# A change to a kernel

A Trainium2 kernel in raw Bass. Each change is traced through the code before it is run; then its result is given, and at the end why.

## The inputs

The reference program's inputs, by name, type and shape:

~~~text
x: float32 [16, 128, 256]
ctx_2048: float32 [16, 128, 256]
L0_attn_wq: float32 [256, 256]
L0_attn_wk: float32 [256, 256]
L0_attn_wv: float32 [256, 256]
L0_attn_wo: float32 [256, 256]
L0_attn_bern_u: float32 [1, 16]
L0_ffn_router_w: float32 [32, 256]
L0_ffn_e_bias: float32 [32]
L0_ffn_W_gate: float32 [32, 256, 128]
L0_ffn_W_up: float32 [32, 256, 128]
L0_ffn_W_down: float32 [32, 128, 256]
L0_ffn_shared_gate: float32 [256, 256]
L0_ffn_shared_up: float32 [256, 256]
L0_ffn_shared_down: float32 [256, 256]
L1_attn_W_key: float32 [64, 256]
L1_attn_W_value: float32 [64, 256]
L1_attn_W_output: float32 [256, 64]
L1_attn_W_shift: float32 [256, 256]
L1_attn_gate: float32 [256]
L1_attn_time_decay: float32 [64]
L1_attn_time_first: float32 [64]
L1_attn_ln_gamma: float32 [256]
L1_attn_ln_beta: float32 [256]
L1_ffn_router_w: float32 [256, 8]
L1_ffn_gate_up_w: float32 [8, 256, 256]
L1_ffn_down_w: float32 [8, 128, 256]
L1_ffn_shared_gate_w: float32 [256, 128]
L1_ffn_shared_up_w: float32 [256, 128]
L1_ffn_shared_down_w: float32 [128, 256]
~~~

## The kernel

This version passes the check below. Parts that the changes do not touch are left out, as marked.

~~~python
from contextlib import ExitStack
import concourse.bass as bass
from concourse import mybir
F32 = mybir.dt.float32
I32 = mybir.dt.int32
U32 = mybir.dt.uint32
ALU = mybir.AluOpType
ACT = mybir.ActivationFunctionType
AX = mybir.AxisListType
NB, T, D = 16, 128, 256
KT = D // 128
EPS = 1e-5
# ... lines 13 to 20 left out
CONST_AT, CONST_COLS = {}, 0
# ... lines 22 to 68 left out
EX1, TOP1, I1 = 8, 2, 128
EXS = EX1 + 1
REGION1 = NB * T + T
TILES1 = NB * TOP1 + EX1 - 1
ROWS1 = EX1 * REGION1 + (EX1 - 1) * T
ROW1 = D + 1
def await_count(eng, sem, count):
    if isinstance(count, int) and count <= 0:
        return
    eng.wait_ge(sem, count)
# ... lines 79 to 86 left out
        self.sem, self.base, self.n = sem, 0, 0
    def did(self, ins):
        ins.then_inc(self.sem, 1)
        self.n += 1
# ... lines 91 to 94 left out
def pipeline(eng, step, head, unroll, last_phase, count=None, per_step=0, total=NB,
             past=0, per_turn=None, begun=0, between=None):
# ... lines 97 to 114 left out
        count.base, count.n = base + turns * n0, 0
# ... lines 116 to 119 left out
def decoder_kernel(nc, A, out):
    with ExitStack() as ctx:
        def keep(name, shape, dt=F32):
            return ctx.enter_context(nc.sbuf_tensor(name, shape, dt))
        def sem(name):
            return ctx.enter_context(nc.semaphore(name))
        bank = ctx.enter_context(nc.psum_tensor("bank", [128, 8, 512], F32))
# ... lines 127 to 130 left out
        rstd = keep("rstd", [128, NB])
# ... lines 132 to 134 left out
        def table(name, rows=128):
            at, width = CONST_AT[name]
            return const[0:rows, at:at + width]
# ... lines 138 to 144 left out
        dve_chain, act_chain = Count(sem("dve_done")), Count(sem("act_done"))
# ... lines 146 to 157 left out
        c_e = keep("c_e", [128, 2, 2, 4, 2 * D])
# ... lines 159 to 161 left out
        c_sq = c_q1[:, 0].rearrange("p o m -> p (o m)")
# ... lines 163 to 169 stand in the diff
            "sT_in_psum", "e_ready", "vT_ready", "pv_done", "inv_ready", "att_ready", "h_ready", "sqc_ready",
# ... lines 171 to 173 left out
        def sb(name, shape, dt=F32):
            return scope.enter_context(nc.sbuf_tensor(name, shape, dt))
# ... lines 176 to 182 left out
        ones = table("ones")
# ... lines 184 to 203 left out
        a_vp = sb("a_vp", [NK0, H0, 32])
# ... lines 205 to 234 left out
        wgu = sb("wgu", [128, EXS, KT, 2 * I0])
# ... lines 236 to 244 left out
        RG = 4
# ... lines 246 to 252 left out
        r_top = sb("r_top", [128, RG, 8])
        r_topi = sb("r_topi", [128, RG, 8], U32)
# ... lines 255 to 284 left out
        slots_zero, y_zero, y_used = sem("slots_zero"), sem("y_zero"), sem("y_used")
# ... lines 286 to 320 left out
        (f_loaded, f_pe, f_h_ready, f_hT_in_psum, f_hT_ready, f_shift_in_psum, f_xs_ready, f_var_ready,
         f_rstd_ready, f_z_ready, f_zT_in_psum, f_zT_ready, f_kv_in_psum, f_k_ready, f_wkvx_ready,
         f_state_ready, f_out_in_psum, f_gate_exp, f_setup) = (sem(x) for x in (
             "f_loaded", "f_pe", "f_h_ready", "f_hT_in_psum", "f_hT_ready", "f_shift_in_psum",
             "f_xs_ready", "f_var_ready", "f_rstd_ready", "f_z_ready", "f_zT_in_psum", "f_zT_ready",
# ... lines 326 to 353 stand in the diff
        o_y = both[:, 0:NB * TOP1 * D].rearrange("p (b k d) -> p b k d", b=NB, k=TOP1)
        l_sig = m_sig[:, :, :].rearrange("p a b -> p (a b)")
        l_hid = [r_t[:, :, :, :].rearrange("p a b c -> p (a b c)"), m_wdn[:, :, :].rearrange("p a b -> p (a b)")]
# ... lines 357 to 362 left out
        xp1_dram = nc.dram_tensor("xp1_dram", (ROWS1, ROW1), F32).ap()
# ... lines 364 to 374 left out
        def stats(dve, count, b, ready=None, way=0):
# ... lines 376 to 379 left out
        def stats_part(dve, count, b, part, ready=None, way=0):
# ... lines 381 to 389 left out
        def pool_rstd(pool, b, done, stats_of=None, ready=None):
            await_count(pool, stats_of or stats_ready, done + b + 1)
# ... lines 392 to 476 left out
        def attn_scalar(act):
            nc.scalar.preload_act_table_set("natural_log_exp_and_others")
            count = act_chain
            def step(n, u, uses):
# ... lines 481 to 492 left out
                if live(n, 0):
# ... lines 494 to 496 left out
                    nc.scalar.copy(a_hT[:, p0], src).then_inc(a_hT_ready, 1)
                    nc.scalar.copy(a_hTk[:, p0, :, 0:SINK], src[:, :, 0:SINK]).then_inc(a_hT_ready, 1)
                    nc.scalar.copy(a_hTk[:, p0, :, SINK:NK0], src[:, :, REC0:T]).then_inc(a_hT_ready, 1)
                if live(n, 3):
                    act.wait_ge(a_s_shifted, n - 2)
                    nc.scalar.activation(a_p[:, p1], a_p[:, p1], ACT.Exp,
                                         scale=HD0 ** -0.5).then_inc(a_p_ready, 1)
                if live(n, 1):
                    act.wait_ge(a_qkv_in_psum, n)
                    await_count(act, a_vp_ready, 2 * (n - VBUF))
                    nc.scalar.copy(a_v[:, (u - 1) % VBUF, :], bank[0:NK0, 2, 0:D]).then_inc(a_v_ready, 1)
                if live(n, 5):
# ... lines 509 to 512 left out
                    nc.scalar.activation(a_inv[:, :], a_inv[:, :], ACT.Exp,
                                         scale=-1.0).then_inc(a_inv_ready, 1)
            pipeline(act, step, 8, 4, 5, count, 1)
        def attn_vector(dve):
            count = dve_chain
            def step(n, u, uses):
# ... lines 519 to 525 left out
                if live(n, 0):
                    dve.wait_ge(rstd_ready, n + 1)
                    await_count(dve, a_hT_in_psum, n - 1)
                    nc.vector.tensor_scalar(a_h[:, p0, :], x_sb[:, n, :], moments[:, n, 0:1],
                                            rstd[:, bass.ds(n, 1)], ALU.subtract, ALU.mult).then_inc(a_h_ready, 1)
# ... lines 531 to 553 left out
                if live(n, 3):
# ... lines 555 to 559 left out
                    nc.vector.tensor_tensor(
                        a_p[:, p1].rearrange("p (b h) k -> p b h k", b=4), s_bank,
                        a_max[:, :].rearrange("p (b h) -> p b h", b=4).unsqueeze(3)
                        .to_broadcast([128, 4, 4, NK0]), ALU.subtract).then_inc(a_s_shifted, 1)
# ... lines 564 to 581 left out
                if live(n, 1):
# ... lines 583 to 587 left out
                    half = HD0 // 2
# ... lines 589 to 593 left out
                    count.did(nc.vector.tensor_tensor(
                        a_cos[:, :].rearrange("p (h c) -> p h c", h=heads), raw,
                        rope_cos.unsqueeze(1).to_broadcast([128, heads, HD0]), ALU.mult))
                    count.sync(dve)
                    nc.vector.tensor_tensor(a_qk[:, p1, :], a_cos[:, :], a_rot[:, :],
                                            ALU.add).then_inc(a_qk_ready, 1)
# ... lines 600 to 606 stand in the diff
                        nc.vector.tensor_tensor(
                            a_vp[:, :, :].rearrange("p (j o) c -> p j o c", o=2)[
# ... lines 609 to 655 left out
        def cross0_tensor(pe, done):
# ... lines 657 to 716 left out
            pe.wait_ge(pad_ready, 3)
            for t in range(NB + 3):
# ... lines 719 to 722 left out
                if t >= 3:
                    pe.wait_ge(S["vT_ready"], 2 * (t - 2))
                    pe.wait_ge(S["e_ready"], HX * (t - 3) + 4)
                    if t == 3:
                        pe.wait_ge(x_ready, done)
# ... lines 728 to 741 left out
        def exps(act, b, c, banks, par, scale):
            for j in range(4):
# ... lines 744 to 746 left out
                nc.scalar.activation(c_e[:, b % 2, par, j, :], bank[:, banks[j], :], ACT.Exp,
                                     scale=scale).then_inc(cross["e_ready"], 1)
# ... lines 749 to 752 left out
        def inverse(act):
            act_chain.sync(act)
            nc.scalar.activation(c_inv[:, :], c_inv[:, :], ACT.Exp, scale=-1.0).then_inc(cross["inv_ready"], 1)
        def cross0_scalar(act):
            S = cross
            for t in range(NB + 4):
                if t >= 4:
                    inverse_log(act, t - 4, 0)
                if 1 <= t <= NB:
                    act.wait_ge(S["mT_in_psum"], t)
                    await_count(act, S["q1_ready"], t - 1)
# ... lines 764 to 769 stand in the diff
        def attend(dve, b, c, pv, done):
            dve.wait_ge(cross["inv_ready"], c + 1)
            await_count(dve, x_ready, done + b)
            nc.vector.tensor_tensor(c_att[:, :], bank[:, pv, 0:D], c_inv[:, :],
                                    ALU.mult).then_inc(cross["att_ready"], 1)
        def cross0_vector(dve, done):
            S, count = cross, dve_chain
            def row_max(t, par, j):
                dve.wait_ge(S["s_in_psum"], HX * t + 4 * par + j + 1)
                if par == 0 and j == 0:
                    dve.wait_ge(pad_ready, 3)
                    await_count(dve, S["mT_in_psum"], t - 1)
                at = parity_rows(par, j)
# ... lines 783 to 786 left out
            for t in range(NB + 4):
                b = t - 4
                for par in range(2):
                    for j in range(4):
# ... lines 791 to 794 left out
                        if b >= 0 and par == 1 and j < 3:
                            if j == 0:
                                dve.wait_ge(x_ready, done + b + 1)
# ... lines 798 to 813 left out
        def cross0_prepare(pool, b):
# ... lines 815 to 819 left out
            for par in range(2):
                nc.gpsimd.tensor_scalar(
                    c_k[:, b % 4, par, :], c_ctx[:, b % 2, :], table("parity")[:, par:par + 1],
                    table("one_row")[:, par:par + 1], ALU.mult, ALU.add).then_inc(S["k_ready"], 1)
# ... lines 824 to 836 left out
        def cross0_gpsimd(pool, rdone):
            S = cross
            for t in range(NB + 5):
                if 1 <= t <= NB:
# ... lines 841 to 843 left out
                    nc.gpsimd.tensor_tensor(
                        c_q1[:, (t - 1) % 2].rearrange("p o m -> p (o m)"),
                        c_qm[:, (t - 1) % 2].rearrange("p o m -> p (o m)"), c_mx[:, :],
                        ALU.subtract).then_inc(S["q1_ready"], 1)
# ... lines 848 to 886 left out
        def cross1_tensor(pe, done):
            S = cross
            def scores_T(t, par):
# ... lines 890 to 893 left out
                for half in range(2):
                    for j in range(4):
# ... lines 896 to 906 left out
                        mm = nc.tensor.matmul(
                            bank[:, ring1(t, 5 * par + j), half * D:half * D + D],
                            head_rows(c_kn[:, b % 2, half * 128:half * 128 + 128], j),
                            head_rows(c_qn[:, b % 2, par, :], j), start=True, stop=True,
                            tile_position=(32 * j, 0))
                        if half == 1:
                            mm.then_inc(S["sT_in_psum"], 1)
            pe.wait_ge(f_xs_ready, NB)
            pe.wait_ge(f_wkvx_ready, NB)
# ... lines 916 to 922 stand in the diff
                    scores_T(t, 0)
                if t < NB:
# ... lines 925 to 927 left out
                    nc.tensor.matmul(bank[:, ring1(t, 4), :], table("group_ones"), c_sq[:, :],
                                     start=True, stop=True).then_inc(S["ss_in_psum"], 1)
                if 3 <= t < NB + 3:
                    pe.wait_ge(S["vT_ready"], 2 * (NB + t - 2))
                    pe.wait_ge(S["e_ready"], HX * (NB + t - 3) + 4)
                    if t == 3:
                        pe.wait_ge(x_ready, done)
# ... lines 935 to 963 stand in the diff
                    act.wait_ge(S["ss_ready"], t)
# ... lines 965 to 967 left out
                if 1 <= t <= NB:
                    count.sync(act)
                    nc.scalar.activation(c_ss[:, :], c_ss[:, :], ACT.Exp,
                                         scale=-0.5).then_inc(S["inv_norm"], 1)
# ... lines 972 to 975 left out
                if 7 <= t < NB + 7:
# ... lines 977 to 989 stand in the diff
                    await_count(dve, S["unit_ready"], 3 * (t - 1))
                    nc.vector.tensor_scalar(
                        c_h[:, t % 2, :], x_sb[:, t, :], moments[:, t, 0:1], rstd[:, t:t + 1],
                        ALU.subtract, ALU.mult).then_inc(S["h_ready"], 1)
# ... lines 994 to 997 left out
                if 1 <= t <= NB:
# ... lines 999 to 1003 left out
                    for par in range(2):
                        nc.vector.scalar_tensor_tensor(
                            c_qn[:, p1, par, :], c_h[:, p1, :], table("parity")[:, par:par + 1],
# ... lines 1007 to 1011 left out
                                            ALU.max).then_inc(S["ss_ready"], 1)
# ... lines 1013 to 1037 stand in the diff
                    nc.gpsimd.tensor_copy(rows1[:, :, :, D], table("back_to1").rearrange("p (b k) -> p b k", k=TOP1)
                                          ).then_inc(back_to_ready, 1)
# ... lines 1040 to 1049 left out
                    residual(pool, t - 4, NB + t - 4)
                if 2 <= t < NB + 2:
# ... lines 1052 to 1061 stand in the diff
                    load_context(sp, t, NB + t, (cross["unit_ready"], 3 * (t - 1)))
                if t >= 1:
                    load_contextT(sp, t - 1, NB + t - 1)
        def shared_tensor(pe, done):
            def step(n, u, uses):
# ... lines 1067 to 1094 left out
                if live(n, 2):
                    pe.wait_ge(m_hidT_ready, n - 1)
                    await_count(pe, x_ready, done + n - 2)
# ... lines 1098 to 1105 left out
                    nc.tensor.matmul(rank, table("before"), r_chosen[:, :, :], start=True, stop=False)
# ... lines 1107 to 1116 left out
        def shared_scalar(act, done):
            def step(n, u, uses):
                if live(n, 1):
                    act.wait_ge(m_gu_in_psum, n)
                    await_count(act, m_hid_ready, n - 2)
                    nc.scalar.activation(m_sig[:, (u - 1) % 2, :], bank[:, SGU[(u - 1) % 2], 0:SH0],
                                         ACT.Sigmoid).then_inc(m_sig_ready, 1)
# ... lines 1124 to 1134 left out
                if live(n, 0):
                    act.wait_ge(m_logit_in_psum, n + 1)
                    await_count(act, r_taken, uses(RG, RG))
                    nc.scalar.activation(r_score[:, u % RG, :], bank[:, 1, 0:EX0],
                                         ACT.Sigmoid).then_inc(m_s_ready, 1)
# ... lines 1140 to 1142 left out
        def shared_vector(dve, done):
# ... lines 1144 to 1227 left out
            def step(n, u, uses):
                nonlocal experts
                if live(n, 0):
                    dve.wait_ge(rstd_ready, done + n + 1)
                    nc.vector.tensor_scalar(
                        rows[:, n, 0:D], x_sb[:, n, :], moments[:, n, 0:1],
                        rstd[:, bass.ds(n, 1)], ALU.subtract, ALU.mult).then_inc(m_h_ready, 1)
# ... lines 1235 to 1256 left out
            seq(nc.vector.memset(r_seen[:, :], 0.0))
# ... lines 1258 to 1264 stand in the diff
                    pool.wait_ge(m_slot_ready, b // RG + 1)
                    pool.wait_ge(m_h_ready, b + RG)
                for k in range(TOP0):
                    pool.indirect_dma_start(
                        out=xp_dram, out_offset=bass.IndirectOffsetOnAxis(ap=m_slot[:, b, k:k + 1], axis=0),
# ... lines 1270 to 1303 left out
        def expert_scalar(act):
            def step(n, u, uses):
# ... lines 1306 to 1310 left out
                if live(n, 2, EX0):
                    act.wait_ge(d_hidT_in_psum, n - 1)
                    await_count(act, d_y_in_psum, n - 3)
                    nc.scalar.copy(d_hidT[:, u % 2, :], bank[:, 2, 0:CAP]).then_inc(d_hidT_ready, 1)
                if live(n, 1, EX0):
                    act.wait_ge(d_gu_in_psum, n)
                    await_count(act, d_hid_ready, n - 1)
                    nc.scalar.activation(d_sig[:, :], bank[0:CAP, GU[(u - 1) % 2], 0:I0],
                                         ACT.Sigmoid).then_inc(d_sig_ready, 1)
# ... lines 1320 to 1432 left out
        def shift_scalar(act, done):
            count = act_chain
            def step(n, u, uses):
                p0, p1 = u % 2, (u - 1) % 2
                if live(n, 4):
# ... lines 1438 to 1440 left out
                    count.did(nc.scalar.activation(e, bank[0:NS, KV[p0], 0:T], ACT.Exp, bias=f_bias[:, 2:3],
                                                   scale=-1.0))
# ... lines 1443 to 1453 left out
                if live(n, 1):
# ... lines 1455 to 1457 left out
                    half = T // 2
                    nc.scalar.copy(f_hT[:, p1, :, 0:half], src[:, :, half:T]).then_inc(f_hT_ready, 1)
                    nc.scalar.copy(f_hT[:, p1, :, half:T], src[:, :, 0:half]).then_inc(f_hT_ready, 1)
            nc.scalar.preload_act_table_set("natural_log_exp_and_others")
            act.wait_ge(x_ready, done)
# ... lines 1463 to 1470 left out
            nc.scalar.activation(gate, gate, ACT.Exp, scale=-1.0).then_inc(f_gate_exp, 1)
# ... lines 1472 to 1474 left out
        def shift_vector(dve, done, rdone):
            count = dve_chain
            def step(n, u, uses):
                p0, p1 = u % 2, (u - 1) % 2
                if live(n, 3):
                    dve.wait_ge(f_rstd_ready, n - 2)
                    await_count(dve, f_zT_in_psum, n - 3)
                    nc.vector.tensor_scalar(
                        f_z[:, :], f_xs[:, p1, :], f_mom[:, p1, 0:1], f_rstd[:, p1:p1 + 1],
                        ALU.subtract, ALU.mult).then_inc(f_z_ready, 1)
                if live(n, 1):
                    dve.wait_ge(collect_rstd, n)
                    await_count(dve, f_hT_in_psum, n - 2)
                    nc.vector.tensor_scalar(
                        f_h[:, p1, :], x_sb[:, n - 1, :], moments[:, n - 1, 0:1],
                        rstd[:, bass.ds(n - 1, 1)], ALU.subtract, ALU.mult).then_inc(f_h_ready, 1)
# ... lines 1491 to 1524 left out
                if live(n, 5) and not live(n, 0):
                    dve.wait_ge(x_ready, done + n - 4)
                    stats(dve, count, n - 5)
                if live(n, 0):
                    dve.wait_ge(y_in[u % GB], 16 * uses(0, GB))
                    beside = live(n, 5)
                    for k in range(TOP0):
# ... lines 1532 to 1539 left out
                        if beside and k < 3:
                            if k == 0:
                                dve.wait_ge(x_ready, done + n - 4)
# ... lines 1543 to 1573 left out
                    pool_rstd(pool, n, 0, collect_stats, collect_rstd)
# ... lines 1575 to 1581 stand in the diff
        def route_logits(pe, r):
            pe.wait_ge(l_hT_ready, r + 1)
            for t in range(KT):
                mm = nc.tensor.matmul(bank[:, 3, D:D + EX1], l_hT[:, t, r, :], l_wr[:, t, :],
                                      start=(t == 0), stop=(t == KT - 1))
# ... lines 1587 to 1609 stand in the diff
            pe.wait_ge(l_hid_ready, g + 1)
            for q in range(2 * g, 2 * g + 2):
                await_count(pe, x_ready, done + 2 * (q - 1))
                for i in range(2):
                    b = 2 * (q % 2) + i
                    mm = nc.tensor.matmul(bank[:, (2, 5)[q % 2], i * D:i * D + D], l_hid[g % 2][:, b * T:b * T + T],
                                          wdn[:, EX1, :], start=True, stop=True)
                mm.then_inc(l_out_in_psum, 1)
        def keep_hT(act, r):
            act.wait_ge(l_hT_in_psum, r + 1)
            nc.scalar.copy(l_hT[:, :, r, :], bank[:, 3, 0:D].rearrange("p (t c) -> p t c", t=KT)
# ... lines 1621 to 1640 stand in the diff
            nc.vector.tensor_scalar(l_h[:, r % 2, :], x_sb[:, r, :], moments[:, r, 0:1], rstd[:, r:r + 1],
# ... lines 1642 to 1696 stand in the diff
            count.did(nc.vector.tensor_reduce(l_all[:, :], l_chosen[:, :, :].rearrange("p b e -> p e b"), AX.X,
# ... lines 1698 to 1707 stand in the diff
            else:
                ins.then_inc(l_seen_ready, 1)
        def shared_hidden(dve, g):
# ... lines 1711 to 1719 stand in the diff
            nc.vector.tensor_tensor(x_sb[:, 2 * q:2 * q + 2, :].rearrange("p b d -> p (b d)"), bank[:, (2, 5)[q % 2], :],
                                    x_sb[:, 2 * q:2 * q + 2, :].rearrange("p b d -> p (b d)"),
                                    ALU.add).then_inc(x_ready, 2)
        def plan_vector(dve):
            count = dve_chain
            tt, stt = nc.vector.tensor_tensor, nc.vector.scalar_tensor_tensor
# ... lines 1726 to 1734 stand in the diff
            seq(nc.vector.tensor_tensor_scan(l_tiles[:, 1, :], ones[:, 0:EX1], l_tiles[:, 0, :], 0.0,
                                             ALU.mult, ALU.add))
            seq(tt(l_past[:, :, :], table("tile").unsqueeze(2).to_broadcast([128, TILES1, EX1]),
                   l_tiles[:, 1, :].unsqueeze(1).to_broadcast([128, TILES1, EX1]), ALU.is_ge))
            seq(nc.vector.tensor_reduce(l_of[:, 0, :], l_past[:, :, :], AX.X, ALU.add))
            nc.vector.tensor_copy(l_expert[:, :], l_of[:, 0, :]).then_inc(l_plan_ready, 1)
            seq(tt(l_past[:, :, :], l_past[:, :, :],
                   l_tiles[:, 0, :].unsqueeze(1).to_broadcast([128, TILES1, EX1]), ALU.mult))
            seq(nc.vector.tensor_reduce(l_of[:, 1, :], l_past[:, :, :], AX.X, ALU.add))
            seq(stt(l_of[:, 1, :], l_of[:, 1, :], -float(T), table("tile_row"), ALU.mult, ALU.add))
# ... lines 1745 to 1751 stand in the diff
                    expert[n] = pe.value_load(l_expert[0:1, n:n + 1], min_val=0, max_val=EX1)
# ... lines 1753 to 1782 left out
        def tile_scalar(act):
            for n in range(TILES1 + 3):
# ... lines 1785 to 1790 left out
                if live(n, 1, TILES1):
                    act.wait_ge(d_gu_in_psum, c)
                    act.wait_ge(d_hid_ready, c - 2)
                    nc.scalar.activation(t_sig[:, (c - 1) % 2, :], bank[:, 6 + (c - 1) % 2, 0:I1],
                                         ACT.Sigmoid).then_inc(d_sig_ready, 1)
# ... lines 1796 to 1825 left out
        def combine_vector(dve, done):
            dve.wait_ge(x_ready, done)
            for q in range(NB // 2):
                dve.wait_ge(ring_in[q], 32 * EX0 // RING + 16)
                for k in range(TOP1):
                    if k:
                        dve_chain.sync(dve)
                    ins = nc.vector.tensor_tensor(x_sb[:, 2 * q:2 * q + 2, :], o_y[:, 2 * q:2 * q + 2, k, :],
                                                  x_sb[:, 2 * q:2 * q + 2, :], ALU.add)
                    if k < TOP1 - 1:
# ... lines 1836 to 1842 stand in the diff
                    out=xp1_dram, out_offset=bass.IndirectOffsetOnAxis(ap=l_slot[:, b, k:k + 1], axis=0),
                    in_=rows1[:, b, k, :], in_offset=None, bounds_check=ROWS1 - 1,
                    oob_is_err=False).then_inc(l_sent, 16)
        def tile_gpsimd(pool):
            for n in range(TILES1):
# ... lines 1848 to 1851 left out
                pool.indirect_dma_start(
                    out=back1_dram, out_offset=bass.IndirectOffsetOnAxis(ap=t_to[:, n % YBUF:n % YBUF + 1], axis=0),
# ... lines 1854 to 1867 stand in the diff
                sp.wait_ge(d_to_ready, c - XBUF + 1)
                first = sp.value_load(l_row[0:1, n:n + 1], min_val=0, max_val=ROWS1 - T)
                sp.dma_start(d_x[:, c % XBUF, 0:ROW1],
                             xp1_dram[bass.ds(first, T), :]).then_inc(d_x_in[c % XBUF], 16)
# ... lines 1872 to 1884 left out
        def load_router_inputs(sp):
            for t, name in ((m_wr, "routerT"), (m_wgu, "shared_guT"), (m_wdn, "shared_downT")):
# ... lines 1887 to 1900 stand in the diff
        def load_back(sp, b):
# ... lines 1902 to 1907 left out
        def load_shift_inputs(sp):
# ... lines 1909 to 1911 left out
            sp.dma_start(f_gate[:, 0, :], A["gate"].to_broadcast([128, D])).then_inc(f_loaded, 16)
# ... lines 1913 to 1945 left out
        def _(pool):
            nc.gpsimd.memset(minus_half[:, :], -0.5).then_inc(const_ready, 1)
            nc.gpsimd.memset(zero_eps[:, 0:1], 0.0).then_inc(const_ready, 1)
# ... lines 1949 to 1955 stand in the diff
            pool.wait_ge(pad_ready, 3)
# ... lines 1957 to 1967 left out
        def _(sp):
# ... lines 1969 to 1972 left out
                sp.dma_start(t, A[name].rearrange("(t p) o -> p t o", p=128)).then_inc(w_loaded, 16)
# ... lines 1974 to 1979 stand in the diff
            expert_sync(sp)
# ... lines 1981 to 1983 left out
            sp.dma_start(l_wr[:, :, :], A["router1"].rearrange("(t p) o -> p t o", p=128)
                         ).then_inc(l_loaded, 16)
            for t in range(KT):
                sp.dma_start(wgu[:, 0:EX1, t, :],
                             A["gate_up"][:, t * 128:(t + 1) * 128, :].rearrange("e p i -> p e i")
                             ).then_inc(l_loaded, 16)
            sp.dma_start(wgu[:, EX1], A["shared1_gu"].rearrange("(t p) i -> p t i", p=128)
                         ).then_inc(l_loaded, 16)
            sp.dma_start(wdn[:, 0:EX1, :], A["down"].rearrange("e p o -> p e o")).then_inc(l_loaded, 16)
            sp.dma_start(wdn[:, EX1, :], A["shared1_down"]).then_inc(l_loaded, 16)
# ... lines 1994 to 2036 left out
~~~

## The check

Each version is built for the chip and then run in the instruction-level simulator with its race detector on. The run must end, and the outputs must be finite and agree with the reference within bounds. A version can fail by a data race, a semaphore race, a deadlock, NaN or inf, wrong values, a read of memory that it has not written, or a refusal by the build. The simulator fills memory that was never written with NaN and refuses most reads of bytes that still belong to an earlier tile. The race detector takes semaphore waits and drains, with what follows from them, as order. Queue order serves between TensorE's matmuls and transposes, except in the row-tile case below; on another engine it does not order a compute instruction's write after an earlier compute instruction's read, whatever the distance. It also counts as data races, when nothing orders them, two engines on one PSUM bank and 32-partition quadrant, reads included; two matmuls from different row tiles of one tiling mode into one bank and quadrant; and two Pool instructions in which different Q7 cores both read or both write the same 16 partitions, the cores being counted from each operand's start partition. A wait on an engine's compute instruction covers its earlier compute instructions. Most reads of SBUF or PSUM bytes last written under another tensor's name are refused, padding included.

## Change 1, to the kernel above

~~~diff
--- before.py
+++ after.py
@@ -163,7 +163,7 @@
         c_ss = c_q1[:, 1].rearrange("p o m -> p (o m)")
         c_qn = c_k[:, 2:4]
         c_kn = c_k[:, 1]
-        pad_ready = sem("pad_ready")
+        pad_ready, a_vp_zero = sem("pad_ready"), sem("a_vp_zero")
         cross = {k: [sem(f"c_{k}{i}") for i in range(m)] for k, m in (("ctx_in", 2), ("vT_in", 2))}
         cross |= {k: sem(f"c_{k}") for k in (
             "k_ready", "qm_ready", "s_in_psum", "max_ready", "mT_in_psum", "mx_ready", "q1_ready",
@@ -326,28 +326,28 @@
              "f_kv_in_psum", "f_k_ready", "f_wkvx_ready", "f_state_ready", "f_out_in_psum", "f_gate_exp",
              "f_setup"))
         l_wr = sb("l_wr", [128, KT, EX1])
+        LG = 4
         XT, HIDT = (3, 4), (5, 2)
-        l_ranks = bank[:, 3, D + 32:D + 32 + RG * EX1].rearrange("p (b e) -> p b e", e=EX1)
+        l_ranks = bank[:, 3, D + 32:D + 32 + LG * EX1].rearrange("p (b e) -> p b e", e=EX1)
         l_totals = bank[:, 3, D + 16:D + 16 + EX1]
         l_h = m_hc
         l_hT = h_all[:, :, :].rearrange("p (t b) c -> p t (b c)", t=KT).rearrange("p t (b c) -> p t b c", b=NB)
         spare = c_max[:, :, :, :, :].rearrange("p a b c d -> p (a b c d)")
-        l_logit = spare[:, 0:64].rearrange("p (a b c) -> p a b c", a=2, b=RG)
-        l_prob = spare[:, 64:72].rearrange("p (b c) -> p b c", b=RG)
-        l_scale = spare[:, 72:80].rearrange("p (b c) -> p b c", b=RG)
-        l_pick = spare[:, 88:96].rearrange("p (b c) -> p b c", b=RG)
-        l_rank = spare[:, 96:104].rearrange("p (b c) -> p b c", b=RG)
+        l_logit = spare[:, 0:16 * LG].rearrange("p (a b c) -> p a b c", a=2, b=LG)
+        l_prob = spare[:, 64:64 + 2 * LG].rearrange("p (b c) -> p b c", b=LG)
+        l_scale = spare[:, 72:72 + 2 * LG].rearrange("p (b c) -> p b c", b=LG)
+        l_pick = spare[:, 88:88 + 2 * LG].rearrange("p (b c) -> p b c", b=LG)
+        l_rank = spare[:, 96:96 + 2 * LG].rearrange("p (b c) -> p b c", b=LG)
         l_tiles = spare[:, 104:120].rearrange("p (a b) -> p a b", a=2)
-        l_hot = spare[:, 128:192].rearrange("p (a b c) -> p a b c", a=RG, b=TOP1)
-        l_t = spare[:, 192:256].rearrange("p (a b c) -> p a b c", a=RG, b=TOP1)
+        l_hot = spare[:, 128:128 + 16 * LG].rearrange("p (a b c) -> p a b c", a=LG, b=TOP1)
+        l_t = spare[:, 192:192 + 16 * LG].rearrange("p (a b c) -> p a b c", a=LG, b=TOP1)
         l_over = spare[:, 256:384].rearrange("p (a b) -> p a b", a=EX1)
         l_past = spare[:, 384:696].rearrange("p (a b) -> p a b", a=TILES1)
         l_of = spare[:, 696:774].rearrange("p (a b) -> p a b", a=2)
-        l_chosen = spare[:, 774:806].rearrange("p (a b) -> p a b", a=RG)
+        l_chosen = spare[:, 774:774 + 8 * LG].rearrange("p (a b) -> p a b", a=LG)
         l_seen = sb("l_seen", [128, EX1])
         l_all = sb("l_all", [128, EX1])
         l_slot = sb("l_slot", [128, NB, TOP1], U32)
-        l_fill = sb("l_fill", [128, EX1], I32)
         l_expert = sb("l_expert", [128, TILES1], I32)
         l_row = sb("l_row", [128, TILES1], I32)
         rows1 = both[:, 0:NB * TOP1 * ROW1].rearrange("p (b k d) -> p b k d", b=NB, k=TOP1)
@@ -600,7 +600,7 @@
                 if live(n, 4):
                     count.sync(dve)
                     await_count(dve, a_o_in_psum, n - 4)
-                    dve.wait_ge(pad_ready, 1)
+                    dve.wait_ge(a_vp_zero, 1)
                     for odd in range(2):
                         pick = [x.rearrange("p (j o c) -> p j o c", o=2, c=HD0)[:, :, odd, :]
                                 for x in (a_add[:, :], a_v[:, u % VBUF, :])]
@@ -764,6 +764,8 @@
                     nc.scalar.copy(c_mx[:, :], bank[:, ring0(t - 1, 16), :]).then_inc(S["mx_ready"], 1)
                 if t >= 4:
                     inverse(act)
+                if t == 2:
+                    act.wait_ge(slots_zero, 16 * 9)
                 if 2 <= t < NB + 2:
                     for par in range(2):
                         exps(act, t - 2, t - 2, [ring0(t, 4 + 8 * par + j) for j in range(4)], par, DX ** -0.5)
@@ -916,7 +918,7 @@
             pe.wait_ge(f_hT_ready, 2 * NB)
             pe.wait_ge(f_zT_ready, NB)
             pe.wait_ge(l_loaded, 16 * 6)
-            for t in range(NB + 12):
+            for t in range(NB + 9):
                 if 7 <= t < NB + 7:
                     turn_rows(pe, t - 7)
                 if 2 <= t < NB + 2:
@@ -935,29 +937,32 @@
                     pe.wait_ge(S["att_ready"], NB + t - 3)
                     weigh(pe, t - 3, 0, 0, 4)
                     weigh(pe, t - 3, 0, 1, 4)
-                if t >= NB + 3 and (t - NB - 3) % 2 == 0 and t < NB + 11:
-                    shared_gate_up(pe, (t - NB - 3) // 2)
+                if t == NB + 3:
+                    shared_gate_up(pe, 0)
                 if 7 <= t < NB + 7:
                     route_logits(pe, t - 7)
+                if t == NB + 6:
+                    shared_gate_up(pe, 1)
                 if 2 <= t < NB + 2:
                     scores_T(t, 1)
-                if t >= 12 and t % RG == 0 and t < NB + 12:
-                    rank_rows(pe, t // RG - 3)
+                if chosen_at(t, 8):
+                    rank_rows(pe, (t - 8) // LG - 1)
                 if 3 <= t < NB + 3:
                     pe.wait_ge(S["e_ready"], HX * (NB + t - 3) + 8)
                     weigh(pe, t - 3, 1, 0, 4)
                     weigh(pe, t - 3, 1, 1, 4).then_inc(S["pv_done"], 1)
-                if t == NB + 9:
-                    count_rows(pe)
-                if t >= NB + 4 and (t - NB - 4) % 2 == 0:
-                    shared_down(pe, (t - NB - 4) // 2, done + NB)
+            count_rows(pe)
+            for g in range(NB // RG):
+                shared_down(pe, g, done + NB)
+                if g + 2 < NB // RG:
+                    shared_gate_up(pe, g + 2)
         def cross1_scalar(act):
             S, count = cross, act_chain
-            for t in range(NB + 11):
+            for t in range(NB + 9):
                 if t == NB + 4:
                     nc.scalar.preload_act_table(ACT.Sigmoid)
-                if t >= 12 and t % RG == 0:
-                    pick_probs(act, t // RG - 3)
+                if chosen_at(t, 8):
+                    pick_probs(act, (t - 8) // LG - 1)
                 if 4 <= t < NB + 4:
                     inverse_log(act, NB + t - 4, 4)
                 if 1 <= t <= NB:
@@ -977,13 +982,15 @@
                     keep_logits(act, t - 7)
                 if 2 <= t < NB + 2:
                     exps(act, t - 2, NB + t - 2, [ring1(t, 5 + j) for j in range(4)], 1, 5.0)
-                if t >= NB + 4 and (t - NB - 4) % 2 == 0:
-                    shared_sigmoid(act, (t - NB - 4) // 2)
+                if t in (NB + 4, NB + 7):
+                    shared_sigmoid(act, (t - NB - 4) // 3)
+            for g in range(2, NB // RG):
+                shared_sigmoid(act, g)
         def cross1_vector(dve, done, rdone):
             S, count = cross, dve_chain
             count.did(nc.vector.memset(l_seen[:, :], 0.0))
             count.sync(dve)
-            for t in range(NB + 13):
+            for t in range(NB + LG + 8):
                 b = t - 4 if t < NB + 4 else -1
                 if t < NB:
                     dve.wait_ge(rstd_ready, rdone + t + 1)
@@ -1013,25 +1020,24 @@
                 if b >= 0:
                     dve.wait_ge(x_ready, done + b + 1)
                     stats(dve, count, b)
-                if 13 <= t:
-                    weighted_rows(dve, t - 13)
-                if t >= 11 and t % RG == 3 and t < NB + 11:
-                    top_picks(dve, t // RG - 2)
-                if t >= 12 and t % RG == 0 and t < NB + 12:
-                    row_scales(dve, t // RG - 3)
-                    row_slots(dve, t // RG - 3)
-                if t >= NB + 4 and (t - NB - 4) % 2 == 0 and t < NB + 12:
-                    shared_hidden(dve, (t - NB - 4) // 2)
-                if t >= NB + 5 and (t - NB - 5) % 2 == 0 and t < NB + 11:
-                    shared_add(dve, t - NB - 5)
-                    shared_add(dve, t - NB - 4)
-                if t == NB + 9:
-                    plan_vector(dve)
-            for q in range(NB // 2 - 2, NB // 2):
-                shared_add(dve, q)
+                if chosen_at(t, 7):
+                    top_picks(dve, (t - 7) // LG - 1)
+                if chosen_at(t, 8):
+                    row_scales(dve, (t - 8) // LG - 1)
+                    row_slots(dve, (t - 8) // LG - 1)
+                if t >= LG + 8:
+                    weighted_rows(dve, t - LG - 8)
+                if t in (NB + 4, NB + 7):
+                    shared_hidden(dve, (t - NB - 4) // 3)
+            plan_vector(dve)
+            for g in range(NB // RG):
+                shared_add(dve, 2 * g)
+                shared_add(dve, 2 * g + 1)
+                if g + 2 < NB // RG:
+                    shared_hidden(dve, g + 2)
         def cross1_gpsimd(pool, rdone):
             S = cross
-            for t in range(NB + 14):
+            for t in range(NB + LG + 9):
                 if t == 2:
                     pool.wait_ge(y_used, NB)
                     pool.wait_ge(rows_sent, 16 * NB * TOP0)
@@ -1052,10 +1058,11 @@
                     weights_padded(pool, t - 2, NB + t - 2)
                 if 5 <= t < NB + 5:
                     pool_rstd(pool, t - 5, rdone + NB)
-                if t == 13:
+                if t == LG + 9:
                     pool.wait_ge(back_to_ready, 2)
-                if 14 <= t < NB + 14:
-                    send_rows(pool, t - 14)
+                    pool.wait_ge(slots_zero, 16 * 14)
+                if t >= LG + 9:
+                    send_rows(pool, t - LG - 9)
         def cross1_sync(sp):
             for t in range(NB + 1):
                 if t < NB:
@@ -1258,7 +1265,7 @@
             for n in range(NB + RG):
                 step(n, n, buffer_uses(n))
         def dispatch_gpsimd(pool):
-            pool.wait_ge(slots_zero, 16 * 6)
+            pool.wait_ge(slots_zero, 16 * 14)
             pool.wait_ge(back_to_ready, 1)
             for b in range(NB):
                 if b % RG == 0:
@@ -1575,7 +1582,7 @@
         def turn_rows(pe, r):
             pe.wait_ge(l_h_ready, r + 1)
             await_count(pe, l_logit_ready, r)
-            await_count(pe, l_slot_ready, (r - 2) // RG)
+            await_count(pe, l_slot_ready, (r - 2) // LG)
             for t in range(KT):
                 mm = nc.tensor.transpose(bank[:, 3, t * T:(t + 1) * T], l_h[:, r % 2, t * 128:(t + 1) * 128], ident)
             mm.then_inc(l_hT_in_psum, 1)
@@ -1587,23 +1594,23 @@
             mm.then_inc(l_logit_in_psum, 1)
         def rank_rows(pe, g):
             pe.wait_ge(l_hot_ready, g + 1)
-            pe.wait_ge(l_logit_ready, min(RG * g + 6, NB))
+            pe.wait_ge(l_logit_ready, min(LG * g + LG + 2, NB))
             nc.tensor.matmul(l_ranks, table("before"), l_chosen[:, :, :], start=True, stop=False)
-            for b in range(RG - 1):
-                nc.tensor.matmul(l_ranks[:, b + 1:RG, :], ones,
-                                 l_chosen[:, b:b + 1, :].to_broadcast([128, RG - 1 - b, EX1]),
+            for b in range(LG - 1):
+                nc.tensor.matmul(l_ranks[:, b + 1:LG, :], ones,
+                                 l_chosen[:, b:b + 1, :].to_broadcast([128, LG - 1 - b, EX1]),
                                  start=False, stop=False)
-            nc.tensor.matmul(l_ranks, ones, l_seen[:, :].unsqueeze(1).to_broadcast([128, RG, EX1]),
+            nc.tensor.matmul(l_ranks, ones, l_seen[:, :].unsqueeze(1).to_broadcast([128, LG, EX1]),
                              start=False, stop=True).then_inc(l_rank_in_psum, 1)
         def count_rows(pe):
             pe.wait_ge(l_seen_ready, 1)
             nc.tensor.matmul(l_totals, ones, l_seen[:, :], start=True, stop=True).then_inc(l_rank_in_psum, 1)
         def shared_gate_up(pe, g):
             pe.wait_ge(l_hT_ready, RG * g + RG)
-            await_count(pe, l_hid_ready, g)
+            await_count(pe, l_hid_ready, g - 1)
             for half in range(2):
                 for t in range(KT):
-                    mm = nc.tensor.matmul(bank[:, half, :], wgu[:, EX1, t, half * I1:half * I1 + I1],
+                    mm = nc.tensor.matmul(bank[:, 6 * (g % 2) + half, :], wgu[:, EX1, t, half * I1:half * I1 + I1],
                                           l_hT[:, t, RG * g:RG * g + RG, :], start=(t == 0), stop=(t == KT - 1))
             mm.then_inc(l_gu_in_psum, 1)
         def shared_down(pe, g, done):
@@ -1621,20 +1628,24 @@
                            ).then_inc(l_hT_ready, 1)
         def keep_logits(act, r):
             act.wait_ge(l_logit_in_psum, r + 1)
-            await_count(act, l_hot_ready, r // RG - 1)
-            nc.scalar.copy(l_logit[:, r // RG % 2, r % RG, :], bank[:, 3, D:D + EX1]).then_inc(l_logit_ready, 1)
+            await_count(act, l_hot_ready, r // LG - 1)
+            nc.scalar.copy(l_logit[:, r // LG % 2, r % LG, :], bank[:, 3, D:D + EX1]).then_inc(l_logit_ready, 1)
+        def exp_probs(g):
+            return LG * g + LG + 8 < NB + 4
+        def chosen_at(t, lag):
+            return t >= LG + lag and (t - LG - lag) % LG == 0 and t <= NB + lag
         def pick_probs(act, g):
             act.wait_ge(l_top_ready, g + 1)
             await_count(act, l_scale_ready, g)
-            if g < 2:
-                nc.scalar.activation(l_prob[:, :, :], r_top[:, :, 0:TOP1], ACT.Exp, scale=-1.0
+            if exp_probs(g):
+                nc.scalar.activation(l_prob[:, :, :], r_top[:, 0:LG, 0:TOP1], ACT.Exp, scale=-1.0
                                      ).then_inc(l_prob_ready, 1)
             else:
-                nc.scalar.activation(l_prob[:, :, :], r_top[:, :, 0:TOP1], ACT.Sigmoid).then_inc(l_prob_ready, 1)
+                nc.scalar.activation(l_prob[:, :, :], r_top[:, 0:LG, 0:TOP1], ACT.Sigmoid).then_inc(l_prob_ready, 1)
         def shared_sigmoid(act, g):
             act.wait_ge(l_gu_in_psum, g + 1)
             await_count(act, l_hid_ready, g)
-            nc.scalar.activation(l_sig[:, :], bank[:, 0, :], ACT.Sigmoid).then_inc(l_sig_ready, 1)
+            nc.scalar.activation(l_sig[:, :], bank[:, 6 * (g % 2), :], ACT.Sigmoid).then_inc(l_sig_ready, 1)
         def row_norm(dve, r, rdone):
             dve.wait_ge(rstd_ready, rdone + r + 1)
             await_count(dve, l_hT_in_psum, r - 1)
@@ -1642,55 +1653,55 @@
                                     ALU.subtract, ALU.mult).then_inc(l_h_ready, 1)
         def top_picks(dve, g):
             count = dve_chain
-            dve.wait_ge(l_logit_ready, RG * g + RG)
+            dve.wait_ge(l_logit_ready, LG * g + LG)
             await_count(dve, l_prob_ready, g)
             logit = l_logit[:, g % 2]
-            for b in range(RG):
+            for b in range(LG):
                 ins = nc.vector.max(r_top[:, b, :], logit[:, b, :])
-                if b < RG - 1:
+                if b < LG - 1:
                     count.did(ins)
             ins.then_inc(l_top_ready, 1)
             count.sync(dve)
             dve.wait_ge(l_top_ready, g + 1)
-            for b in range(RG):
+            for b in range(LG):
                 if b == 0:
                     hold(dve)
                 count.did(nc.vector.max_index(r_topi[:, b, :], r_top[:, b, :], logit[:, b, :]))
             count.sync(dve)
-            count.did(nc.vector.tensor_copy(l_pick[:, :, :], r_topi[:, :, 0:TOP1]))
+            count.did(nc.vector.tensor_copy(l_pick[:, :, :], r_topi[:, 0:LG, 0:TOP1]))
             count.sync(dve)
             await_count(dve, l_rank_in_psum, g)
             count.did(nc.vector.tensor_tensor(
-                l_hot[:, :, :, :], table("iota32")[:, 0:EX1].unsqueeze(1).unsqueeze(2).to_broadcast([128, RG, TOP1, EX1]),
-                l_pick[:, :, :].unsqueeze(3).to_broadcast([128, RG, TOP1, EX1]), ALU.is_equal))
+                l_hot[:, :, :, :], table("iota32")[:, 0:EX1].unsqueeze(1).unsqueeze(2).to_broadcast([128, LG, TOP1, EX1]),
+                l_pick[:, :, :].unsqueeze(3).to_broadcast([128, LG, TOP1, EX1]), ALU.is_equal))
             count.sync(dve)
             nc.vector.tensor_tensor(l_chosen[:, :, :], l_hot[:, :, 0, :], l_hot[:, :, 1, :],
                                     ALU.add).then_inc(l_hot_ready, 1)
         def row_scales(dve, g):
-            count, b0 = dve_chain, RG * g
+            count, b0 = dve_chain, LG * g
             dve.wait_ge(l_prob_ready, g + 1)
-            if g < 2:
+            if exp_probs(g):
                 count.did(nc.vector.tensor_scalar(l_prob[:, :, :], l_prob[:, :, :], 1.0, None, ALU.add))
                 count.sync(dve)
                 count.did(nc.vector.reciprocal(l_prob[:, :, :], l_prob[:, :, :]))
                 count.sync(dve)
-            await_count(dve, l_row_ready, TOP1 * RG * g)
+            await_count(dve, l_row_ready, TOP1 * LG * g)
             nc.vector.tensor_tensor(
-                l_scale[:, :, :], l_prob[:, :, :], rstd[:, b0:b0 + RG].unsqueeze(2).to_broadcast([128, RG, TOP1]),
+                l_scale[:, :, :], l_prob[:, :, :], rstd[:, b0:b0 + LG].unsqueeze(2).to_broadcast([128, LG, TOP1]),
                 ALU.mult).then_inc(l_scale_ready, 1)
         def weighted_rows(dve, b):
-            dve.wait_ge(l_scale_ready, b // RG + 1)
+            dve.wait_ge(l_scale_ready, b // LG + 1)
             if b == 0:
                 dve.wait_ge(back_to_ready, 2)
             for k in range(TOP1):
                 nc.vector.tensor_scalar(rows1[:, b, k, 0:D], x_sb[:, b, :], moments[:, b, 0:1],
-                                        l_scale[:, b % RG, k:k + 1], ALU.subtract,
+                                        l_scale[:, b % LG, k:k + 1], ALU.subtract,
                                         ALU.mult).then_inc(l_row_ready, 1)
         def row_slots(dve, g):
             count = dve_chain
             dve.wait_ge(l_rank_in_psum, g + 1)
             count.did(nc.vector.tensor_tensor(
-                l_t[:, :, :, :], l_hot[:, :, :, :], l_ranks.unsqueeze(2).to_broadcast([128, RG, TOP1, EX1]),
+                l_t[:, :, :, :], l_hot[:, :, :, :], l_ranks.unsqueeze(2).to_broadcast([128, LG, TOP1, EX1]),
                 ALU.mult))
             count.sync(dve)
             count.did(nc.vector.tensor_reduce(l_rank[:, :, :], l_t[:, :, :, :], AX.X, ALU.add))
@@ -1698,10 +1709,10 @@
                                               ALU.add))
             count.sync(dve)
             nc.vector.scalar_tensor_tensor(
-                l_slot[:, RG * g:RG * g + RG, :], l_pick[:, :, :], float(REGION1), l_rank[:, :, :],
+                l_slot[:, LG * g:LG * g + LG, :], l_pick[:, :, :], float(REGION1), l_rank[:, :, :],
                 ALU.mult, ALU.add).then_inc(l_slot_ready, 1)
             ins = nc.vector.tensor_tensor(l_seen[:, :], l_seen[:, :], l_all[:, :], ALU.add)
-            if RG * g + RG < NB:
+            if LG * g + LG < NB:
                 count.did(ins)
                 count.sync(dve)
                 dve.wait_ge(l_slot_ready, g + 1)
@@ -1711,9 +1722,9 @@
             count = dve_chain
             dve.wait_ge(l_sig_ready, g + 1)
             await_count(dve, l_out_in_psum, 2 * (g - 1))
-            count.did(nc.vector.tensor_tensor(l_sig[:, :], bank[:, 0, :], l_sig[:, :], ALU.mult))
+            count.did(nc.vector.tensor_tensor(l_sig[:, :], bank[:, 6 * (g % 2), :], l_sig[:, :], ALU.mult))
             count.sync(dve)
-            nc.vector.tensor_tensor(l_hid[g % 2], bank[:, 1, :], l_sig[:, :], ALU.mult).then_inc(l_hid_ready, 1)
+            nc.vector.tensor_tensor(l_hid[g % 2], bank[:, 6 * (g % 2) + 1, :], l_sig[:, :], ALU.mult).then_inc(l_hid_ready, 1)
         def shared_add(dve, q):
             dve.wait_ge(l_out_in_psum, q + 1)
             dve.wait_ge(l_row_ready, TOP1 * (2 * q + 2))
@@ -1726,9 +1737,7 @@
             def seq(ins):
                 count.did(ins)
                 count.sync(dve)
-            dve.wait_ge(l_rank_in_psum, NB // RG + 1)
-            stt(l_fill[:, :], table("iota32")[:, 0:EX1], float(REGION1), l_totals, ALU.mult, ALU.add
-                ).then_inc(l_plan_ready, 1)
+            dve.wait_ge(l_rank_in_psum, NB // LG + 1)
             seq(tt(l_over[:, :, :], l_totals.unsqueeze(2).to_broadcast([128, EX1, NB]),
                    table("tile_row")[:, 0:NB].unsqueeze(1).to_broadcast([128, EX1, NB]), ALU.is_gt))
             seq(nc.vector.tensor_reduce(l_tiles[:, 0, :], l_over[:, :, :], AX.X, ALU.add))
@@ -1745,7 +1754,7 @@
             stt(l_row[:, :], l_of[:, 0, :], float(REGION1), l_of[:, 1, :], ALU.mult, ALU.add
                 ).then_inc(l_plan_ready, 1)
         def tile_tensor(pe):
-            pe.wait_ge(l_plan_ready, 2)
+            pe.wait_ge(l_plan_ready, 1)
             expert = {}
             def chosen(n):
                 if n < TILES1:
@@ -1836,7 +1845,7 @@
                         dve_chain.did(ins)
                 ins.then_inc(x_ready, 2)
         def send_rows(pool, b):
-            pool.wait_ge(l_slot_ready, b // RG + 1)
+            pool.wait_ge(l_slot_ready, b // LG + 1)
             for k in range(TOP1):
                 pool.wait_ge(l_row_ready, TOP1 * b + k + 1)
                 pool.indirect_dma_start(
@@ -1854,14 +1863,8 @@
                     in_=t_y[:, n % YBUF, :], in_offset=None, bounds_check=TOP1 * NB * T - 1,
                     oob_is_err=False).then_inc(t_sent[n % 4], 16)
         def moe1_sync(sp):
-            sp.wait_ge(l_plan_ready, 1)
-            for e in range(EX1):
-                first = sp.value_load(l_fill[0:1, e:e + 1], min_val=0, max_val=EX1 * REGION1)
-                sp.dma_start(xp1_dram[bass.ds(first, T), :],
-                             xp1_dram[EX1 * REGION1:EX1 * REGION1 + T, :]).then_inc(l_loaded, 16)
-            sp.wait_ge(l_loaded, 16 * (6 + EX1))
             sp.wait_ge(l_sent, 16 * NB * TOP1)
-            sp.wait_ge(l_plan_ready, 3)
+            sp.wait_ge(l_plan_ready, 2)
             for n in range(TILES1):
                 c = EX0 + n
                 sp.wait_ge(d_xT_in_psum, c - XBUF + 1)
@@ -1887,14 +1890,20 @@
                 sp.dma_start(t[:, :, :], A[name].rearrange("(t p) o -> p t o", p=128)
                              ).then_inc(m_w_loaded, 16)
             sp.dma_start(m_bias[:, :], A["e_bias"].to_broadcast([128, EX0])).then_inc(m_w_loaded, 16)
+        def zero_regions(sp):
+            sp.wait_ge(pad_ready, 1)
+            flat = xp1_dram[:, :].rearrange("r d -> (r d)").rearrange("(p n) -> p n", p=128)
+            zero = c_e[:, 0].rearrange("p a b c -> p (a b c)")
+            for at in range(0, ROWS1 * ROW1 // 128, 4096):
+                width = min(4096, ROWS1 * ROW1 // 128 - at)
+                sp.dma_start(flat[:, at:at + width], zero[:, 0:width]).then_inc(slots_zero, 16)
         def zero_slots(sp):
             sp.wait_ge(y_zero, 1)
+            sp.wait_ge(slots_zero, 16 * 9)
             zero = g_y[:, :, :, :].rearrange("p b k d -> p (b k d)")
             for i in range(5):
                 sp.dma_start(xp_dram[i * 512:(i + 1) * 512, :].rearrange("(p r) d -> p (r d)", p=128),
                              zero[:, 0:4 * ROW]).then_inc(slots_zero, 16)
-            sp.dma_start(xp1_dram[EX1 * REGION1:ROWS1, :].rearrange("(p r) d -> p (r d)", p=128),
-                         zero[:, 0:(EX1 - 1) * ROW1]).then_inc(slots_zero, 16)
         def zero_back(sp, b):
             sp.dma_start(back_dram[b * 512:(b + 1) * 512, :].rearrange("(p r) d -> p (r d)", p=128),
                          g_y[:, b % GB].rearrange("p k d -> p (k d)")).then_inc(back_zero, 16)
@@ -1949,7 +1958,8 @@
             nc.gpsimd.memset(zero_eps[:, 1:2], EPS).then_inc(const_ready, 1)
             pool.wait_ge(const_ready, 3)
             attn_gpsimd(pool)
-            nc.gpsimd.memset(a_vp[:, :, :], 0.0).then_inc(pad_ready, 1)
+            nc.gpsimd.memset(a_vp[:, :, :], 0.0).then_inc(a_vp_zero, 1)
+            nc.gpsimd.memset(c_e[:, 0], 0.0).then_inc(pad_ready, 1)
             nc.gpsimd.memset(c_vT[:, :, :, :, :], 0.0).then_inc(pad_ready, 1)
             pool.wait_ge(pad_ready, 2)
             nc.gpsimd.memset(c_max[:, :, :, :, :], 0.0).then_inc(pad_ready, 1)
@@ -1974,6 +1984,7 @@
             sp.dma_start(bern[:, 0, :], A["bern_u"].to_broadcast([NK0, H0])).then_inc(w_loaded, 16)
             for q in range(1, 4):
                 load_x(sp, q)
+            zero_regions(sp)
             cross0_sync(sp)
             for e in range(RING):
                 load_expert(sp, e, e)
~~~

### Trace

1. Inventory, in the diff's order.
- New semaphore `a_vp_zero`.
- `LG = 4` replaces `RG` in the `l_*` views of `spare` and bank 3. `l_fill` is removed.
- The attention DVE wait becomes `a_vp_zero` 1.
- `cross0_scalar` waits `slots_zero` 144 at t == 2.
- `cross1_tensor`, `cross1_scalar`, `cross1_vector` and `cross1_gpsimd` get new ranges. The shared expert moves partly behind the loops, and `plan_vector` and `count_rows` follow the loops.
- `dispatch_gpsimd` waits 16*14.
- `shared_gate_up`, `shared_sigmoid` and `shared_hidden` use banks `6 * (g % 2)` and the next one.
- `l_plan_ready` counts two increments, and the fill DMAs in `moe1_sync` go.
- `zero_regions` is new. `zero_slots` waits 144 and loses its `xp1_dram` DMA.
- Pool adds a memset of `c_e[:, 0]`.

2. Size of `zero_regions`. REGION1 = 2048 + 128 = 2176. ROWS1 = 8*2176 + 7*128 = 18304. 18304*257/128 = 143*257 = 36751 exactly. Steps of 4096 start at 0, ..., 32768, which is 9 DMAs, the last of width 3983. `c_e[:, 0]` is 2*4*512 = 4096 floats per partition. The source fits and 16*9 is the full count.

3. Can a `slots_zero` wait pass on partial counts? The five `zero_slots` DMAs are issued after `sp.wait_ge(slots_zero, 16 * 9)`, so 144 means all nine landed. The total is 144 + 80 = 224 = 16*14, which matches dispatch and `send_rows`. The Trainium skill's DMA page warns about in-flight DMAs sharing a semaphore; only full totals are waited for here.

4. `c_e[:, 0]`: Pool memset, `pad_ready` 1, SP waits 1, DMAs read, ACT waits 144 before `exps` at t = 2. That is the first write to half 0 (b = 0), and b = 1 writes half 1. The read bytes were written under the name `c_e`. Whether attention uses views of `c_e` is in left-out lines; the printed attention buffers have their own names.

5. `pad_ready`: the increments are now c_e, c_vT, c_max, three in all. Pool's `wait_ge(pad_ready, 2)` and the waits for 3 keep their counts. Value 1 is reached by the first of Pool's memsets in issue order, and a Pool queue is strict FIFO. DVE's `a_vp` write waits for `a_vp_zero`, raised by its own memset. All memsets start at partition 0, so no Q7 core overlap arises.

6. Deadlock through SP? SP stops at `pad_ready` 1 until `attn_gpsimd` ends. The weights, `bern_u` and `load_x(sp, q)` for q 1 to 3 are issued before it. Contexts follow, needed only by cross0. ACT's wait at t = 2 depends on SP and Pool and, through `attn_gpsimd`, on DVE's input stats, none of which waits for ACT. The call of `zero_slots` is left out; its new wait is behind `zero_regions` unless it sat earlier on SP, which no printed line shows.

7. `LG` slices: `l_logit` 0:64, `l_prob` 64:72, `l_hot` 128:192, `l_t` 192:256, `l_chosen` 774:806. All equal the old ones. `chosen_at(t, 7)` gives t = 11, 15, 19, 23 with g 0..3; lag 8 gives 12, 16, 20, 24, g 0..3. PE and ACT run to t = 24, enough. `exp_probs`: 12 and 16 are < 20, 20 is not, so g < 2 as before, and Sigmoid is preloaded at t = 20 before `pick_probs(2)`.

8. `weighted_rows` is one step earlier: b = t - 12, t up to 27. At t = 12 `row_scales(0)` stands before it. At t = 16 `row_scales(1)` needs `l_row_ready` 8, and rows 0..3 at t 12..15 gave 8. At t = 24 it needs 24, and rows 0..11 gave 24. `l_scale` is therefore not overwritten early.

9. `send_rows` at Pool t = 13..28, b 0..15. b = 0 needs `l_slot_ready` 1 and `l_row_ready` 1 and 2, from DVE t = 12, which needs PE rank at t = 12. Those use Pool's `residual(8)` at Pool t = 12 and `weights_padded` through t = 11. Nothing reaches to Pool t = 13. b = 4 at t = 17 needs DVE t = 16, the same gap.

10. Do banks 6 and 7 collide at PE t = 22, where `shared_gate_up(pe, 1)` has no hid wait? The `ring1` map is hidden, so assume it uses them. On PE at t = 22 `turn_rows(15)` comes first: `pe.wait_ge(l_h_ready, 16)`. `row_norm(15)` waits for rstd of row 15, hence stats, `x_ready`, the residual, `att_ready`, `inv_ready` and ACT's earlier exps. All attention readers have finished, also for the row-tiled `scores_T`. `gate_up(0)` at t = 19 keeps its old place in banks 0 and 1.

11. Reuse. `gate_up(2)` writes 0 and 1 after `l_hid_ready` ≥ 1: `hidden(0)` read both, after ACT's sigmoid. `gate_up(3)` waits 2: `hidden(1)` read 6 and 7. `l_sig` is single: `sigmoid(g)` awaits hid g. `l_hid[g % 2]`: `hidden(2)` awaits out 2, after `down(0)`; `hidden(3)` awaits 4.

12. Tail by hand. PE: count, down0, gu2, down1, gu3, down2, down3. ACT: sig2, sig3. DVE: plan, add0, add1, hid2, add2, add3, hid3, add4..7. Plan needs rank count 5 = 4 + 1; count needs `l_seen_ready` from `row_slots(3)` at t = 24. down0 needs hid 1, done at DVE t = 20. down1's q = 2 awaits x + 2 (add0), q = 3 x + 4 (add1). hid2 needs sig 3, from gu3rd count 3 and hid 2, both available. down2 needs hid 3, add2 and add3. hid3 needs gu count 4, issued after down1. down3 needs hid 4, add4, add5. No cycle.

13. In-loop order: ACT sig(1) at t = 23 needs hid 1 (DVE t = 20); DVE hid(1) at t = 23 follows `top_picks(3)`, whose 16 logits come from ACT t = 22. No cycle here either.

14. Tile phase. It writes banks 6 and 7 again after PE's down3, which waited `l_hid_ready` 4, so gu3's readers are done. Bank 3: `l_totals` is read only by `l_over`, before the `l_expert` copy that raises `l_plan_ready` to 1. `tile_tensor` waits 1, SP waits 2 for `l_row`: correct without the fill increment.

15. Removed fill DMAs. They put zeros behind each expert's rows; now the whole `xp1_dram` is zero, column D and the tail included, before Pool's scatter (wait 224). SP reads after `l_sent` complete. `l_loaded` still reaches 16*6 (1+2+1+1+1) for PE. The values read are the same zeros.

16. Weighing: no printed line yields a fault. The riskiest new access is `gate_up(1)` into banks 6 and 7, closed by `pe.wait_ge(l_h_ready, r + 1)` in `turn_rows(15)`. Next is the DMA read of `c_e[:, 0]`, closed by `act.wait_ge(slots_zero, 16 * 9)`. What remains is hidden aliasing of `c_e` and the placement of `zero_slots`. The forecast is a pass.

Verdict before the run: it passes the check (chance of passing: 80 in 100).

### Result

The version passed the check. It also gave the right result on a Trainium2 chip.

## Why change 1 passed

A near version deadlocked:

~~~text
DeadlockException: Deadlock detected!
simulate(): machine quiescent with 21 timeline(s) still parked — deadlock:
  core 0 I-12844: parked on SemWait { wait: SyncWait { sync_type: semaphore, id: 244, ant_name: Some("l_scale_ready"), wait_mode: sem_ge_imm, wait_value: Some(4), wait_reg: None }, receive_overhead_ns: 7 }
  core 0 I-14640: parked on SemWait { wait: SyncWait { sync_type: semaphore, id: 248, ant_name: Some("l_slot_ready"), wait_mode: sem_ge_imm, wait_value: Some(4), wait_reg: None }, receive_overhead_ns: 8 }
[cut]
~~~

From that version to this one:

~~~diff
--- before.py
+++ after.py
@@ -1634,5 +1634,5 @@
             return LG * g + LG + 8 < NB + 4
         def chosen_at(t, lag):
-            return t >= LG + lag and (t - LG - lag) % LG == 0 and t < NB + lag
+            return t >= LG + lag and (t - LG - lag) % LG == 0 and t <= NB + lag
         def pick_probs(act, g):
             act.wait_ge(l_top_ready, g + 1)
~~~

The version holds because every wait for a fourth group of rows has its fourth increment. `chosen_at` decides when a group is handled. With LG = 4 and NB = 16, group 3 falls at t = LG + lag + 12 = NB + lag: 23 for lag 7 and 24 for lag 8. The test `t <= NB + lag` admits exactly that trip. The loops reach it: `range(NB + 9)` on TensorE and ScalarE ends at 24, and `range(NB + LG + 8)` on VectorE ends at 27.

The near version wrote `t < NB + lag`, so groups 0 to 2 ran and group 3 did not. `row_scales(3)` and `row_slots(3)` were skipped, leaving `l_scale_ready` and `l_slot_ready` at 3. Its message shows waits for 4 on both. Among the printed waits only `dve.wait_ge(l_scale_ready, b // LG + 1)` in `weighted_rows` and `pool.wait_ge(l_slot_ready, b // LG + 1)` in `send_rows` reach 4, first at b = 12. The instruction ids are not named by engine, so the pairing is likely, though well supported by the counts.

The rule comes from the code: a `wait_ge` passes only if enough increments are issued. The message confirms it. The result shows that this version passes both the simulator and the chip.

The trace in hindsight. The forecast was right. Step 7 decided it: it ran `chosen_at` to t = 23 and 24 with g 0..3 and checked that TensorE and ScalarE reach t = 24. Steps 8 and 12 then used that fourth group in the row and rank counts. Step 16 ranked the accesses to banks 6 and 7 and to `c_e` as riskiest, while the near version broke at the upper bound in `chosen_at`.



Steps 4, 6, 9 and 10 rested partly on left-out lines: views of `c_e`, the call of `zero_slots`, the needs of the Pool loop and `ring1`. The pass settles those doubts for the simulator run, and the right result on the chip agrees.

To carry over. When loop trips are regrouped under a new predicate, compute the trip of the last group, check that both the predicate and each engine's loop range include it, and compare the total increments with the largest wait.
